# A change to a kernel

A Trainium2 kernel in raw Bass. Each change is traced through the code before it is run; then its result is given, and at the end why.

## The inputs

The reference program's inputs, by name, type and shape:

~~~text
L0_attn_hidden_states: float32 [8, 512, 128]
L0_attn_norm_w: float32 [128]
L0_attn_in_proj_w: float32 [128, 5152]
L0_attn_conv_w: float32 [3072, 4]
L0_attn_conv_b: float32 [3072]
L0_attn_dt_bias: float32 [32]
L0_attn_A_log: float32 [32]
L0_attn_D: float32 [32]
L0_attn_gate_norm_w: float32 [2048]
L0_attn_out_proj_w: float32 [2048, 128]
L0_ffn_ln1_g: float32 [128]
L0_ffn_ln1_b: float32 [128]
L0_ffn_w1: float32 [512, 128]
L0_ffn_b1: float32 [512]
L0_ffn_ln2_g: float32 [512]
L0_ffn_ln2_b: float32 [512]
L0_ffn_w2: float32 [128, 512]
L0_ffn_b2: float32 [128]
~~~

## The kernel

This version passes the check below. Parts that the changes do not touch are left out, as marked.

~~~python
from contextlib import ExitStack
import numpy as np
import concourse.bass as bass
from concourse import mybir
F32 = mybir.dt.float32
F32R = mybir.dt.float32r
BF16 = mybir.dt.bfloat16
ALU = mybir.AluOpType
ACT = mybir.ActivationFunctionType
AX_X = mybir.AxisListType.X
P = 128
NB, S, DM = 8, 512, 128
H, HP, G, NS, KW = 32, 64, 8, 64, 4
DI = H * HP
CH = S // P
NCH = NB * CH
UNITS, R = G // 2, 4
SLOTS = UNITS * R
TILES = 10
CONVS = 6
# ... lines 21 to 24 left out
Z0, X0, B0, C0, DT0 = 0, DI, 2 * DI, 2 * DI + G * NS, 2 * DI + 2 * G * NS
DPROJ = DT0 + H
# ... lines 27 to 95 left out
def build(nc, hid_in, norm_w, in_w, conv_w, conv_b, dt_bias, a_log, d_skip, gnorm_w, out_w,
          ln1_g, ln1_b, w1, b1, ln2_g, ln2_b, w2, b2, out):
    ctx = ExitStack()
    with ctx:
# ... lines 100 to 103 left out
        def sem(name):
            return ctx.enter_context(nc.semaphore(name))
        ident4 = sb("ident4", [P, S])
        ident = ident4[:, 0:P]
        sel = sb("sel", [96, SLOTS, 2 * P], BF16)
# ... lines 109 to 113 left out
        w_out = sb("w_out", [P, SLOTS, DM])
        nw = sb("nw", [P, 1])
        cw = sb("cw", [P, UNITS, CONVS, KW])
        cb_bias = sb("cb_bias", [P, UNITS, CONVS])
        dskip = sb("dskip", [P, SLOTS])
        gnw = sb("gnw", [P, SLOTS])
        dtb = sb("dtb", [P, H])
        alog = sb("alog", [P, H])
        aexp = sb("aexp", [P, 2, H])
# ... lines 123 to 131 left out
        dt_all = sb("dt_all", [P, NCH, H])
        da_parts = sb("da_parts", [96, NB * S], BF16)
        pr_parts = sb("pr_parts", [96, NB * S], BF16)
# ... lines 135 to 143 left out
        chan = sb("chan", [P, 2 * CONVS - 1, S])
# ... lines 145 to 161 left out
        def chan_of(q, t):
            return 0 if t == 0 else 1 + (CONVS - 1) * (q % 2) + t - 1
# ... lines 164 to 172 left out
        raw_w2 = gated[:, :, :, :].rearrange("p a b s -> p (a b s)")[:, 2048:2048 + DPROJ - 4096]
        work = chan[:, :, :].rearrange("p a s -> p (a s)")
        gflat = gated[:, :, :, :].rearrange("p a b s -> p (a b s)")
        gate_flat, cdec_flat = (t.rearrange("p a s -> p (a s)") for t in (gate[:, :, :], cdec[:, :, :]))
        quarter = [gate_flat[:, 0:1024], gate_flat[:, 1024:2048], cdec_flat[:, 0:1024], cdec_flat[:, 1024:2048]]
        xg = [t.rearrange("p (c d) -> p c d", d=DM) for t in quarter]
        wk = [t.rearrange("p a s -> p (a s)") for t in (xdt[:, 0:2, :], xdt[:, 2:4, :], ssum[:, :, :], cbs[:, :, :])] + [gflat[:, 0:1024]]
        stat = gflat[:, 1024:2048]
        bn_in = stat[:, 0:6 * NCH].rearrange("p (c k) -> p c k", k=6)
        mv_in = stat[:, 192:192 + 2 * NCH].rearrange("p (c k) -> p c k", k=2)
        mean, var = mv_in[:, :, 0], mv_in[:, :, 1]
        var_eps, root, newton, r1, r2, r12, res_scale, res_bias = (stat[:, 256 + 32 * i:288 + 32 * i] for i in range(8))
        ones_p = stat[:, 512:640]
        da3 = work[:, 4096:5632].bitcast(BF16).rearrange("p (k b i) -> p k b i", k=3, b=NB)
        pr3 = raw_w[:, 2048:3584].bitcast(BF16).rearrange("p (k b i) -> p k b i", k=3, b=NB)
        xn_cm = (sq, rbs)
        w_dt = raw_w2[:, DT0 - 4096:DT0 - 4096 + H]
        prod = raw_w[:, 1024:2048]
        zeros = bt[:, 0, :]
        da_cols, pr_cols = (t[:, :].rearrange("p (c b i) -> p c b i", c=CH, b=NB) for t in (da_parts, pr_parts))
        w_loaded = [sem(f"w_loaded_{q}") for q in range(UNITS)]
        aux_loaded = sem("aux_loaded")
        w2_loaded = sem("w2_loaded")
        wo_loaded = sem("wo_loaded")
        small_loaded = sem("small_loaded")
        x_loaded = [sem(f"x_loaded_{i}") for i in range(4)]
        consts = sem("consts")
        ident_done = sem("ident_done")
# ... lines 201 to 206 stand in the diff
        in_stats = sem("in_stats")
        in_aggr = sem("in_aggr")
        rstep_v = sem("rstep_v")
        rstep_a = sem("rstep_a")
        xn_done = sem("xn_done")
        xn_t = sem("xn_t")
        xn_copied = sem("xn_copied")
        resid = sem("resid")
        w_norm = sem("w_norm")
        whi = sem("whi")
        wlo = sem("wlo")
        raw_parts = sem("raw_parts")
        raw_parts_v = sem("raw_parts_v")
        da_part = sem("da_part")
        da_rest = sem("da_rest")
        da_third = sem("da_third")
        pr_part = sem("pr_part")
        pr_rest = sem("pr_rest")
        pr_third = sem("pr_third")
        da_moved = sem("da_moved")
        pr_moved = sem("pr_moved")
        dt_mm = sem("dt_mm")
        dt_raw = sem("dt_raw")
        dtstep_v = sem("dtstep_v")
        dtstep_a = sem("dtstep_a")
        pr_t = sem("pr_t")
        wo_scaled = sem("wo_scaled")
# ... lines 234 to 350 left out
        def squares(i, half):
            return result_bank(i, half)[:, 2 * WCOL:2 * WCOL + 4].rearrange("p (c k) -> p c k", k=2)[:, :, 0:1]
        def reach(eng, s, value):
            if value > 0:
                eng.wait_ge(s, value)
        def item(i):
            return 0 <= i < NB
        def tile_sources(q):
            found = []
            bsrc = raw_w2[:, P * q:P * q + P]
            csrc = raw_w2[:, G * NS + P * q:G * NS + P * q + P]
            found.append((0, (bsrc, lambda w: w[:, q, 0, :])))
            found.append((1, (csrc, lambda w: w[:, q, 1, :])))
            for t0, at in ((2, X0), (CONVS, Z0)):
                src = raw_w[:, at + 512 * q:at + 512 * q + 512].rearrange("p (a r d) -> p r a d", a=2, r=R)
                found.append((t0, (src, lambda w, t0=t0: w[:, q, t0:t0 + R, :].rearrange("p r (a d) -> p r a d", a=2))))
            return found
        NSMALL = 2 + 2 * UNITS * 2 + 4 + 4
        def conv_of(b, ci):
            return (sq, rbs)[ci - 4][:, :] if b == 0 and ci in (4, 5) else conv[:, ci % 4, :]
        def misc_position(kind, n, k=0):
            return [j for j, x in enumerate(MISC) if x[0] == n and x[1] == kind][k]
        def misc_of(kind, n, k=0):
            return misc_bank[misc_position(kind, n, k) % 2][:, :]
        block = ctx.enter_context(nc.Block())
        @block.sync
        def _(sp):
# ... lines 378 to 390 stand in the diff
                    half = slice(HP * a, HP * a + HP)
                    for q in range(UNITS):
                        sp.dma_start(cw[half, q, 2:CONVS, :],
                                     conv_w[0:DI].rearrange("(q a r p) k -> q a p r k", q=UNITS, a=2, r=R)[q, a]).then_inc(small_loaded, 16)
                        sp.dma_start(cb_bias[half, q, 2:CONVS],
                                     conv_b[0:DI].rearrange("(q a r p) -> q a p r", q=UNITS, a=2, r=R)[q, a]).then_inc(small_loaded, 16)
                for t, at in ((0, DI), (1, DI + G * NS)):
                    sp.dma_start(cw[:, :, t, :], conv_w[at:at + G * NS].rearrange("(q p) k -> p q k", p=P)).then_inc(small_loaded, 16)
                    sp.dma_start(cb_bias[:, :, t], conv_b[at:at + G * NS].rearrange("(q p) -> p q", p=P)).then_inc(small_loaded, 16)
                sp.dma_start(fg1[:, :], ln1_g.rearrange("(p o) -> p o", o=1)).then_inc(small_loaded, 16)
                for k in range(2):
                    sp.dma_start(fb1[:, k:k + 1], ln1_b.rearrange("(p o) -> p o", o=1)).then_inc(small_loaded, 16)
# ... lines 403 to 408 stand in the diff
                    sp.dma_start(w_out[HP * a:HP * a + HP, R * q:R * q + R, :], src[:, q]).then_inc(wo_loaded, 16)
            for i in range(4):
                sp.wait_ge(xn_done, 8 * i + 8)
                sp.dma_start(xn_dram[:, 8 * i:8 * i + 8, :], raw_t(i)).then_inc(xn_stored, 16)
            with nc.allow_non_contiguous_dma(reason="small parameters"):
                for a in range(2):
                    half = slice(HP * a, HP * a + HP)
                    for q in range(UNITS):
                        sp.dma_start(gnw[half, R * q:R * q + R],
                                     gnorm_w.rearrange("(q a r p) -> q a p r", q=UNITS, a=2, r=R)[q, a]).then_inc(aux_loaded, 16)
                        sp.dma_start(dskip[half, R * q:R * q + R],
                                     d_skip.rearrange("(q a r) -> q a r", q=UNITS, a=2)[q, a:a + 1].broadcast_to([HP, R])).then_inc(aux_loaded, 16)
            for i in range(4):
                sp.wait_ge(resid, 8 * i + 8)
                sp.dma_start(res_dram[:, 8 * i:8 * i + 8, :], xg[i]).then_inc(res_stored, 16)
            for k in range(3):
                if k == 2:
# ... lines 426 to 435 stand in the diff
                    sp.wait_ge(pr_part, k + 1)
                for c in range(CH):
                    sp.dma_start(pr_parts[H * k:H * k + H, NB * P * c:NB * P * c + NB * P],
                                 pr3[H * c:H * c + H, k, :, :].rearrange("p b i -> p (b i)")).then_inc(pr_moved, 16)
            sp.wait_ge(res_stored, 64)
            sp.wait_ge(xn_stored, 64)
            def batch(b):
                if following(b) is not None:
                    if b > 0:
                        sp.wait_ge(xnt_ready, b)
                    sp.dma_start(xn_stage[:, :, :], xn_dram[:, bass.ds((b + 1) * CH, CH), :]).then_inc(staged, 16)
                if not (isinstance(b, int) and b == 0):
                    sp.wait_ge(x1_done, b)
                    sp.dma_start(x1_dram[:, bass.ds((b - 1) * CH, CH), :], r_stage[:, :, :]).then_inc(x1_stored, 16)
                    sp.wait_ge(x1_stored, b * 16)
                sp.dma_start(r_stage[:, :, :], res_dram[:, bass.ds(b * CH, CH), :]).then_inc(res_loaded, 16)
            batch(0)
            for b in range(1, NB - 1):
                batch(b)
            batch(NB - 1)
            sp.wait_ge(silu_done, NB * NCONV)
            sp.dma_start(qw[:, 0, :].rearrange("p (t d) -> p t d", d=DM), w1.rearrange("(t p) d -> p t d", p=P)).then_inc(q_load, 16)
            sp.dma_start(qw[:, 1, :], w2).then_inc(q_load, 16)
            sp.dma_start(b2row[:, :], b2.rearrange("(o h) -> o h", o=1).broadcast_to([P, DM])).then_inc(b2_load, 16)
            def load(i):
                sp.dma_start(fx[i], x1_dram[:, CH * i:CH * i + CH, :]).then_inc(f_loaded[i], 16)
# ... lines 462 to 467 left out
            sp.wait_ge(skipped, NB * SLOTS - 5)
            sp.dma_start(b2beta, ln2_b.rearrange("(o h) -> o h", o=1).broadcast_to([P, HID])).then_inc(rows_load, 16)
            sp.wait_ge(xdt_done, 2 * CH * NB * SLOTS)
            load(2)
            load(3)
            sp.wait_ge(m_done, NB * SLOTS)
            load(4)
            load(5)
            sp.wait_ge(gated_done, NB * SLOTS - 3)
            load(6)
            for i in range(NB):
                sp.wait_ge(f_out, CH * i + CH)
                sp.dma_start(out[i].rearrange("(c p) d -> p c d", p=P), fx[i]).then_inc(f_stored, 16)
            sp.wait_ge(f_stored, 16 * NB)
        @block.gpsimd
        def _(gp):
            gp.memset(ident4[:, :], 0.0).then_inc(consts, 1)
            gp.memset(neghalf[:, :], -0.5).then_inc(consts, 1)
            gp.memset(eps_c[:, :], EPS).then_inc(consts, 1)
            gp.memset(zeros, 0.0).then_inc(consts, 1)
            gp.memset(blockones[:, :], 0.0).then_inc(consts, 1)
            gp.wait_ge(consts, 5)
            i4 = ident4[:, :].rearrange("p (c i) -> p c i", c=CH)
            gp.affine_select(out=i4, in_=i4, compare_op=ALU.not_equal, fill=1.0, base=0,
                             pattern=[[0, CH], [-1, P]], channel_multiplier=1).then_inc(ident_done, 1)
            gp.wait_ge(ident_done, 1)
# ... lines 494 to 503 stand in the diff
                for k, (t0, src) in enumerate(tile_sources(q)):
# ... lines 505 to 520 stand in the diff
                def gate_product():
                    if yy is None:
                        return
                    bb, m = yy
                    v, mr = divmod(m, R)
                    after(gp, gate_done, SLOTS, bb, m)
                    after(gp, skipped, SLOTS, bb, m)
                    gp.tensor_tensor(gated[:, v % 2, mr, :], gated[:, v % 2, mr, :], gate[:, mr, :], ALU.mult).then_inc(gated_done, 1)
                def normalise():
                    if back(b, n, LAG_NORM) is None:
                        return
                    bb, m = back(b, n, LAG_NORM)
                    if b == NB and m >= LATE_M:
                        return
                    v = m // R
                    after(gp, rbc_copied, UNITS, bb, v)
                    after(gp, sq_done, SLOTS, bb, m)
                    gp.tensor_tensor(gated[:, v % 2, m % R, :], gated[:, v % 2, m % R, :], rbs[:, :], ALU.mult).then_inc(normed, 1)
                def decay_product():
                    if back(b, n, LAG_M) is None:
                        return
                    bb, m = back(b, n, LAG_M)
                    mq, mr = divmod(m, R)
                    after(gp, cb_copied, 2 * UNITS, bb, 2 * mq + 1)
                    after(gp, xw_done, NXW * SLOTS, bb, NXW * (m + 1) - 1)
                    gp.tensor_tensor(lm[:, mr, :, :], lm[:, mr, :, :], cbs[:, :, :], ALU.mult).then_inc(m_done, 1)
                def square_sum():
# ... lines 548 to 595 left out
                if not item(i):
                    return
                total = fsq[0][i % 2]
                gp.wait_ge(f_add_v, i + 1)
                for t in range(2, HT):
                    gp.wait_ge(f_sq, HT * i + t + 1)
                    reach(gp, f_add, (HT - 2) * i + t - 2)
                    gp.tensor_tensor(total, total, fsq[t][0], ALU.add).then_inc(f_add, 1)
            def step(i):
                hidden_root(i - 2)
                add_bias(i - 1)
                row_root(i + 2)
                add_squares(i)
            for n in range(SLOTS):
                slot(0, n)
            for b in range(1, NB - 1):
                for n in range(SLOTS):
                    slot(b, n)
            for n in range(SLOTS):
                slot(NB - 1, n)
            for n in range(SLOTS):
                slot(NB, n)
                if n == 2:
                    row_root(0)
                if n == 5:
                    row_root(1)
                for i in POOL_STEPS.get(n, ()):
# ... lines 623 to 628 stand in the diff
                act.wait_ge(rstep_v, ROOT_STEPS[k])
                act.activation(root, var_eps, ACT.Sqrt).then_inc(rstep_a, 1)
            def raw_copy(b):
                act.wait_ge(xn_t, b + 1)
                if b >= 2:
                    act.wait_ge(dt_mm, b - 1)
                act.activation(xn_cm[b % 2][:, :], bank[b % 2][:, :], ACT.Copy).then_inc(xn_copied, 1)
            def scale_weights(q):
                act.wait_ge(w_loaded[q], 16)
                for at in (X0, Z0):
# ... lines 639 to 645 stand in the diff
                fq, t = CONV_ORDER[k]
                act.wait_ge(proj_ready, k + 1)
                act.wait_ge(small_loaded, NSMALL * 16)
                if k >= 4:
# ... lines 650 to 682 stand in the diff
            act.wait_ge(rstep_v, ROOT_ALL)
            for i in range(4):
                for c in range(8):
# ... lines 686 to 691 stand in the diff
            for h in range(2):
                act.wait_ge(pr_t, 4 * h + 4)
                act.activation(da3[:, 0, 4 * h:4 * h + 4, 1:P], bank[2 + h][:, :].rearrange("p (b i) -> p b i", i=P)[:, :, 1:P],
                               ACT.Copy).then_inc(da_part, 1)
            act.wait_ge(da_rest, 2)
# ... lines 697 to 702 stand in the diff
            def expand_root(b, n):
                if back(b, n, LAG_FACTOR) is None:
                    return
                bb, m = back(b, n, LAG_FACTOR)
                v = m // R
                after(act, rstd_done, UNITS, bb, v)
                after(act, rbc_ready, UNITS, bb, v - 1)
                act.activation(rexp[:, :, :], rtok[:, :].unsqueeze(2).broadcast_to([P, 2 * CH, HP]), ACT.Copy).then_inc(rexp_done, 1)
            def slot(b, n):
                q, r = divmod(n, R)
                real = not (isinstance(b, int) and b == NB)
                ssd = back(b, n, LAG_SSD)
                def weigh():
                    if back(b, n, LAG_M) is None:
                        return
                    bb, m = back(b, n, LAG_M)
                    mr = m % R
                    after(act, scanned, 2 * SLOTS, bb, 2 * m + 1)
                    xdt_there(act, bb, m)
                    after(act, s_ready, SLOTS, bb, m - 2)
                    for c in range(CH - 1):
                        for a in range(2):
                            half = slice(HP * a, HP * a + HP)
                            act.activation(xw[:, mr % 2, c, half], xdt[:, mr, P * c + HP * a:P * c + HP * a + HP], ACT.Copy,
                                           scale=lm[:, mr, a, P * c + P - 1:P * c + P]).then_inc(xw_done, 1)
                def convolve():
                    if not real or (b == 0 and n < R):
                        return
                    for t in PLAN[r]:
# ... lines 732 to 734 left out
                        act.activation(conv_of(b, ci), tile_bank(b, n, t)[:, :], ACT.Identity,
                                       scale=cw[:, q, t, KW - 1:KW], bias=cb_bias[:, q, t:t + 1]).then_inc(acc_init, 1)
# ... lines 737 to 753 left out
                def scale_x():
# ... lines 755 to 759 left out
                    for c in range(CH):
                        for a in range(2):
# ... lines 762 to 764 left out
                            act.activation(xdt[:, r, at:at + HP], misc_of("xt", n)[:, at:at + HP], ACT.Copy, scale=dt_h).then_inc(xdt_done, 1)
# ... lines 766 to 779 left out
                def next_high():
# ... lines 781 to 783 left out
                    act.activation(xn_of(xn_hi, following(b)), misc_of("xn", n), ACT.Copy).then_inc(hi_done, 1)
                def copy_variance():
# ... lines 786 to 791 left out
                    act.activation(vtok[:, :], misc_of("var", n)[:, 0:2 * CH], ACT.Identity, scale=1.0 / (DI // G),
                                   bias=eps_c[:, 0:1]).then_inc(var_copied, 1)
                def copy_bt():
# ... lines 795 to 800 left out
                    act.activation(bt[:, :, :], misc_of("bt", n).rearrange("p (c d) -> p c d", c=CH), ACT.Copy).then_inc(bt_copied, 1)
# ... lines 802 to 808 left out
                def copy_cb():
# ... lines 810 to 813 left out
                    for a in range(2):
                        after(act, cb_ready, 2 * UNITS, bb, 2 * v + a)
                        after(act, m_done, SLOTS, bb, m - 1)
                        act.activation(cbs[:, a, :], misc_of("cb", n, a), ACT.Copy).then_inc(cb_copied, 1)
                def copy_factor():
# ... lines 819 to 827 left out
                    act.activation(rbs[:, :], misc_of("rbc", n), ACT.Copy).then_inc(rbc_copied, 1)
# ... lines 829 to 865 left out
            def gelu(i, t):
# ... lines 867 to 871 left out
                act.activation(fge[:, i % 2, t, :], h_bank[t % 2][:, :], ACT.Gelu, scale=qs[:, 12:13],
# ... lines 873 to 878 left out
                    reach(act, f_mm2, i - 1)
                elif t == 1:
                    reach(act, f_add_v, i)
                else:
                    reach(act, f_add, (HT - 2) * (i - 1) + t - 1)
                act.activation(fsq[t][i % 2], fge[:, i % 2, t, :], ACT.Square).then_inc(f_sq, 1)
            def high_rows(i):
                if not item(i):
                    return
                act.wait_ge(f_t, i + 1)
                reach(act, f_mm1, HT * (i - 1))
                act.activation(fhi[i % 2], bank[0][:, :], ACT.Copy, scale=fg1[:, :]).then_inc(f_hi, 1)
            def step(i):
                gelu(i, 0)
                gelu(i, 1)
                high_rows(i + 1)
                hidden_square(i, 0)
                gelu(i, 2)
                hidden_square(i, 1)
                gelu(i, 3)
                if i == 1:
                    expand_root(NB, 9)
                hidden_square(i, 2)
                hidden_square(i, 3)
            for n in range(R):
                slot(0, n)
            act.wait_ge(res_stored, 64)
# ... lines 906 to 915 stand in the diff
                for n in range(SLOTS):
                    slot(b, n)
            for n in range(SLOTS):
                slot(NB - 1, n)
            for n in range(SLOTS):
                slot(NB, n)
                if n == 1:
                    act.wait_ge(q_load, 32)
                    for k in range(2):
                        act.activation(qt[:, k, :], qw[:, k, :], ACT.Abs, accum_out=qs[:, k:k + 1]).then_inc(q_abs, 1)
                if n == 4:
                    act.wait_ge(q_t, 1)
                    act.wait_ge(q_ones, 2)
                    act.activation(w1q[:, :], bank[2][:, :], ACT.Identity, bias=q_magic).then_inc(q_copied, 1)
                if n == 6:
                    for k in range(2):
                        act.wait_ge(q_rows, k + 1)
                        act.activation(qw[:, 0, :], (qw[:, 1, :], qt[:, 1, :])[k], ACT.Copy, accum_out=qs[:, 16 + k:17 + k]).then_inc(q_acc, 1)
                        act.wait_ge(q_acc, k + 1)
                if n == 7:
                    high_rows(0)
                for i in ACT_STEPS.get(n, ()):
                    step(i)
                if n == 7:
                    act.wait_ge(q_t, 2)
                    act.activation(w2x[:, :, 0:DM], bank[3][:, :].rearrange("p (t d) -> p t d", d=DM), ACT.Copy).then_inc(q_copied, 1)
        @block.vector
        def _(dve):
            V = nc.vector
            V.memset(ones_p, 1.0).then_inc(ones_done, 1)
            V.memset(da3[:, :, :, 0:1].rearrange("p k b i -> p (k b) i"), 0.0)
# ... lines 947 to 960 left out
            for k, r in enumerate((r1, r2)):
# ... lines 962 to 968 left out
                if k == 0:
                    dve.wait_ge(col_sum, 1)
                    V.scalar_tensor_tensor(out=w_dt, in0=bank[7][:, 0:H], scalar=-1.0 / DM, in1=w_dt,
# ... lines 972 to 1002 left out
            def slot(b, n):
# ... lines 1004 to 1092 left out
                elif r == 2:
                    taps(0, 2)
                    state_step(0)
                    taps(2, 3)
                    state_step(1)
                    taps(3, 4)
                    chunk_ends()
                    taps(4, 5)
                    state_step(2)
                    taps(5, 6)
                else:
                    state_step(0)
                    taps(0, 1)
                    chunk_ends()
                    taps(1, 2)
                    state_step(1)
                    taps(2, 3)
                    state_step(2)
                if yy is not None:
                    skip()
                if b == NB and n >= LATE_M + LAG_NORM - SLOTS and back(b, n, LAG_NORM) is not None:
                    bb, m = back(b, n, LAG_NORM)
                    v = m // R
                    after(dve, rbc_copied, UNITS, bb, v)
                    after(dve, sq_done, SLOTS, bb, m)
                    V.tensor_tensor(gated[:, v % 2, m % R, :], gated[:, v % 2, m % R, :], rbs[:, :], ALU.mult).then_inc(normed_v, 1)
                if n == XN_SLOT and following(b) is not None:
# ... lines 1120 to 1126 stand in the diff
                V.tensor_tensor(raw3[:, 16 * k:16 * k + 16, :], bank[2 + k][:, :].rearrange("p (c h) -> p c h", h=H),
# ... lines 1128 to 1133 stand in the diff
            series = log1p_series()
            dve.wait_ge(dtstep_a, 1)
            chain(V.tensor_scalar(wk[2], wk[1], -0.5, None, ALU.add))
            chain(V.tensor_scalar(wk[3], wk[2], series[-1], None, ALU.mult))
            for c in series[-2:0:-1]:
                chain(V.scalar_tensor_tensor(out=wk[3], in0=wk[3], scalar=c, in1=wk[2], op0=ALU.add, op1=ALU.mult))
            chain(V.scalar_tensor_tensor(out=wk[3], in0=wk[3], scalar=series[0], in1=wk[1], op0=ALU.add, op1=ALU.mult))
            chain(V.tensor_tensor(dt_all[:, :, :].rearrange("p c h -> p (c h)"), wk[3], wk[0], ALU.add))
            dve.wait_ge(dtstep_a, 2)
            w4 = wk[4].rearrange("p (c h) -> p c h", h=H)
            chain(V.tensor_tensor(w4, dt_all[:, :, :], aexp[:, 0:1, :].broadcast_to([P, NCH, H]), ALU.mult))
            chain(V.scalar_tensor_tensor(out=w4, in0=w4, scalar=200.0, in1=aexp[:, 1:2, :].broadcast_to([P, NCH, H]),
                                         op0=ALU.min, op1=ALU.mult))
            assert step == DT_STEPS, step
            slot(0, 2)
            rest = [wk[k].rearrange("p (b i) -> p b i", b=NB) for k in (2, 3)]
            dve.wait_ge(wlo, 4 * UNITS)
            for h in range(2):
                dve.wait_ge(da_part, h + 1)
                V.tensor_tensor(rest[0][:, 4 * h:4 * h + 4, :], bank[2 + h][:, :].rearrange("p (b i) -> p b i", i=P),
                                da3[:, 0, 4 * h:4 * h + 4, :], ALU.subtract).then_inc(da_rest, 1)
# ... lines 1155 to 1163 stand in the diff
            V.tensor_tensor(pr3[:, 2, :, :], rest[1], pr3[:, 1, :, :], ALU.subtract).then_inc(pr_third, 1)
            dve.wait_ge(res_stored, 64)
            dve.wait_ge(xn_stored, 64)
            dve.wait_ge(aux_loaded, 16 * 4 * UNITS)
            def row_stats(i):
                if not item(i):
                    return
                if i < NB - 1:
                    dve.wait_ge(f_loaded[i], 16)
                else:
                    dve.wait_ge(x1_done, NB)
                reach(dve, f_xn, CH * i)
                for c in range(CH + 1):
                    if c > 0:
                        dve.wait_ge(f_xstats, CH * i + c)
                    if c < CH:
                        V.bn_stats(bn_x[:, c, :], fx[i][:, c, :]).then_inc(f_xstats, 1)
                    if c > 0:
                        V.bn_aggr(mv_x[:, c - 1, :], bn_x[:, c - 1, :]).then_inc(f_xaggr, 1)
            def row_normalise(i):
                if not item(i):
                    return
                dve.wait_ge(f_xr, i + 1)
                reach(dve, f_t, i - 1)
                if i == 0:
                    dve.wait_ge(skipped, NB * SLOTS - R)
                if i == 1:
# ... lines 1191 to 1235 left out
            for n in range(R, SLOTS):
                if n == R + 2:
                    dve.wait_ge(pr_moved, MOVES)
                slot(0, n)
            for b in range(1, NB - 1):
                for n in range(SLOTS):
                    slot(b, n)
# ... lines 1243 to 1280 left out
            for n in range(SLOTS):
                slot(NB - 1, n)
            for n in range(SLOTS):
                slot(NB, n)
# ... lines 1285 to 1309 left out
        def _(pe):
# ... lines 1311 to 1316 left out
            def dt_products(b):
                pe.wait_ge(xn_copied, b + 1)
                pe.wait_ge(wdt_done, 1)
                for c in range(CH):
                    at = H * (CH * (b % 4) + c)
                    last = MM(bank[2 + b // 4][:, at:at + H], xn_cm[b % 2][:, P * c:P * c + P], w_dt, start=True, stop=True)
# ... lines 1323 to 1363 left out
                        break
                if pt == "z":
                    after(pe, gate_done, SLOTS, *who)
                else:
                    after(pe, tap, NTAP, bb, TAP[pn // R, pt, KW - 1])
            def project(b, n, t, who):
                q = n // R
                bb, m = who
                if isinstance(b, int) and b == 0 and n < R:
                    out_b = tile_bank(b, n, t)[:, :]
                else:
                    proj_free(b, proj_position(n, t))
                    out_b = proj_bank[proj_position(n, t) % 2][:, :]
                tile = (m // R, CONVS + m % R) if t == "z" else (q, t)
                wh, wl = w_hi[:, tile[0], tile[1], :], w_lo[:, tile[0], tile[1], :]
                if (q, t) == CONV_ORDER[0]:
                    after(pe, lo_done, 1, b, 0)
                hi, lo = xn_of(xn_hi, bb), xn_of(xn_lo, bb)
                MM(out_b, wh, hi, start=True, stop=False)
                MM(out_b, wh, lo, start=False, stop=False)
                MM(out_b, wl, hi, start=False, stop=True).then_inc(z_ready if t == "z" else proj_ready, 1)
            def spread(bb, m, k):
                i = 3 * m + k
                pm, pk = divmod(i - 2, 3)
                if pk < 2:
                    after(pe, scanned, 2 * SLOTS, bb, 2 * pm + pk)
                else:
                    after(pe, cdec_done, SLOTS, bb, pm)
                if isinstance(bb, int) and (bb, m, k) == (0, 0, 0):
                    pe.wait_ge(da_moved, MOVES)
                    pe.wait_ge(sel_done, 3 * UNITS)
                    pe.wait_ge(pr_scan, NB)
                if (bb, m, k) == (0, 0, 2):
                    pe.wait_ge(pr_moved, MOVES)
                first = (0, P, HP)[k]
                MM(bc_bank[i % 2][:, :].rearrange("p (c i) -> p c i", c=CH), sel[:, m, first:first + P],
                   (pr_cols if k == 2 else da_cols)[:, :, bb, :], start=True, stop=True).then_inc(bc_ready, 1)
            def slot(b, n):
                q, r = divmod(n, R)
                real = not (isinstance(b, int) and b == NB)
                ssd = back(b, n, LAG_SSD)
                ahead = back(b, n + 1, LAG_SSD)
                yy = back(b, n, LAG_Y)
                if isinstance(b, int) and (b, n) == (0, R):
                    pe.wait_ge(tap, NTAP // UNITS)
                def transposes():
                    if ssd is None:
                        return
                    bb, m = ssd
                    mq, mr = divmod(m, R)
                    after(pe, silu_done, NCONV, bb, CONV_ORDER.index((mq, 2 + mr)))
                    misc_free(b, n, "xt")
                    for c in range(CH):
                        last = TR(misc_of("xt", n)[:, P * c:P * c + P], chan[:, chan_of(mq, 2 + mr), P * c:P * c + P], ident)
                    last.then_inc(xt_ready, 1)
                def tiles():
                    if real:
                        for t in PLAN[r]:
                            project(b, n, t, (b, n))
                def states():
                    st = back(b, n, LAG_STATE)
# ... lines 1425 to 1436 left out
                def out_product():
# ... lines 1438 to 1444 left out
                    if m == 0:
                        after(pe, x1_done, 1, bb, -1)
                        pe.wait_ge(wo_scaled, SLOTS)
                    for c in range(CH):
                        tok = slice(P * c, P * c + P)
                        last = MM(out_bank[:, tok], gated[:, (m // R) % 2, m % R, tok], w_out[:, m, :],
# ... lines 1451 to 1640 left out
                pe.wait_ge(x_loaded[b // 2], 16)
                if b >= 2:
                    pe.wait_ge(xn_copied, b - 1)
                for c in range(CH):
                    last = TR(bank[b % 2][:, P * c:P * c + P], xg[b // 2][:, CH * (b % 2) + c, :], ident)
                last.then_inc(xn_t, 1)
            raw_transposes(0)
            raw_transposes(1)
            pe.wait_ge(w_norm, 1)
            pe.wait_ge(ones_done, 1)
            MM(bank[7][:, 0:H], ones_p, w_dt, start=True, stop=True).then_inc(col_sum, 1)
            for b in range(2, NB):
                raw_transposes(b)
                dt_products(b - 2)
                if b == 6:
                    pe.wait_ge(xn_done, CH)
                    for c in range(CH):
                        last = TR(bank[6][:, P * c:P * c + P], raw_t(0)[:, c, :], ident)
                    last.then_inc(xn0_t, 1)
            dt_products(NB - 2)
            dt_products(NB - 1)
            pe.wait_ge(wlo, 4)
            for n in range(R):
                for t in PLAN[n]:
                    project(0, n, t, (0, n))
            pe.wait_ge(dtstep_a, 3)
            pe.wait_ge(dt_raw, 2)
# ... lines 1668 to 1673 stand in the diff
                slot(0, n)
            for b in range(1, NB - 1):
                for n in range(SLOTS):
                    slot(b, n)
            for n in range(SLOTS):
                slot(NB - 1, n)
            for n in range(SLOTS):
                slot(NB, n)
                if n == 2:
                    pe.wait_ge(q_abs, 2)
                    pe.wait_ge(q_ones, 1)
                    pe.wait_ge(gate_done, NB * SLOTS - 2)
                    MM(bank[0][:, 0:2], ones, qs[:, 0:2], start=True, stop=True).then_inc(q_tot, 1)
                if n == 4:
                    pe.wait_ge(q_one, 1)
                    pe.wait_ge(cdec_done, NB * SLOTS)
                    for t in range(HT):
                        last = TR(bank[2][:, P * t:P * t + P], qt[:, 0, P * t:P * t + P], ident)
                    last.then_inc(q_t, 1)
                if n == 5:
                    pe.wait_ge(q_copied, 1)
                    for t in range(HT):
                        last = MM(bank[3][:, 2 * t:2 * t + 2], w1q[:, P * t:P * t + P].bitcast(F32), fb1[:, :], start=True, stop=True)
                    last.then_inc(q_b1, 1)
                if n == 6:
                    row_transposes(0)
                for i in PE_STEPS.get(n, ()):
# ... lines 1701 to 1727 left out
~~~

## The check

Each version is built for the chip and then run in the instruction-level simulator with its race detector on. The run must end, and the outputs must be finite and agree with the reference within bounds. A version can fail by a data race, a semaphore race, a deadlock, NaN or inf, wrong values, a read of memory that it has not written, or a refusal by the build. The simulator fills memory that was never written with NaN and refuses most reads of bytes that still belong to an earlier tile.

## Change 1, to the kernel above

~~~diff
--- before.py
+++ after.py
@@ -201,6 +201,8 @@
         sel_done = sem("sel_done")
         ones_done = sem("ones_done")
         warm = sem("warm")
+        wdt_loaded = sem("wdt_loaded")
+        sel_copied = sem("sel_copied")
         col_sum = sem("col_sum")
         wdt_done = sem("wdt_done")
         xn0_t = sem("xn0_t")
@@ -378,13 +380,12 @@
             x_v = hid_in.rearrange("b (c p) d -> p (b c) d", p=P)
             for i in range(4):
                 sp.dma_start(xg[i], x_v[:, 8 * i:8 * i + 8, :]).then_inc(x_loaded[i], 16)
-            sp.dma_start(raw_w2, in_w[:, 4096:DPROJ]).then_inc(w2_loaded, 16)
+            sp.dma_start(raw_w2[:, 0:DT0 - 4096], in_w[:, 4096:DT0]).then_inc(w2_loaded, 16)
             w_v, raw_v = (t.rearrange("p (k f) -> p k f", k=2) for t in (in_w[:, 0:4096], raw_w))
             def load_unit(q):
                 sp.dma_start(raw_v[:, :, 512 * q:512 * q + 512], w_v[:, :, 512 * q:512 * q + 512]).then_inc(w_loaded[q], 16)
             load_unit(0)
             with nc.allow_non_contiguous_dma(reason="small parameters"):
-                sp.dma_start(nw[:, :], norm_w.rearrange("(p o) -> p o", o=1)).then_inc(w2_loaded, 16)
                 sp.dma_start(dtb[:, :], dt_bias.rearrange("(o h) -> o h", o=1).broadcast_to([P, H])).then_inc(small_loaded, 16)
                 sp.dma_start(alog[:, :], a_log.rearrange("(o h) -> o h", o=1).broadcast_to([P, H])).then_inc(small_loaded, 16)
                 for a in range(2):
@@ -403,6 +404,9 @@
                 sp.dma_start(b1p[:, :], b1.rearrange("(t p) -> p t", p=P)).then_inc(small_loaded, 16)
             for q in range(1, UNITS):
                 load_unit(q)
+            sp.wait_ge(sel_done, UNITS)
+            for k in (1, 2):
+                sp.dma_start(sel[32 * k:32 * k + 32, :, :], sel[0:32, :, :]).then_inc(sel_copied, 16)
             for a in range(2):
                 src = out_w.rearrange("(q a r p) d -> a p q r d", q=UNITS, a=2, r=R)[a]
                 for q in range(UNITS):
@@ -426,10 +430,10 @@
                     sp.wait_ge(da_third, 1)
                 else:
                     sp.wait_ge(da_part, 2 + k)
-                for c in range(CH):
+                for c in range(CH if k < 2 else 2):
                     sp.dma_start(da_parts[H * k:H * k + H, NB * P * c:NB * P * c + NB * P],
                                  da3[H * c:H * c + H, k, :, :].rearrange("p b i -> p (b i)")).then_inc(da_moved, 16)
-            for k in range(3):
+            for k in (1, 2):
                 if k == 2:
                     sp.wait_ge(pr_third, 1)
                 else:
@@ -494,10 +498,10 @@
             for a in range(2):
                 gp.memset(blockones[HP * a:HP * a + HP, a:a + 1], 1.0).then_inc(consts, 1)
                 gp.wait_ge(consts, 6 + a)
-            gp.memset(sel[:, :, :], 0.0).then_inc(consts, 1)
+            gp.memset(sel[0:32, :, :], 0.0).then_inc(consts, 1)
             gp.wait_ge(consts, 8)
-            def select_rows(k, q):
-                part = sel[32 * k:32 * k + 32, :, :].rearrange("k (q r) (a c) -> k q r a c", r=R, a=2)
+            def select_rows(q):
+                part = sel[0:32, :, :].rearrange("k (q r) (a c) -> k q r a c", r=R, a=2)
                 gp.affine_select(out=part[:, q], in_=part[:, q], compare_op=ALU.not_equal, fill=1.0, base=-8 * q,
                                  pattern=[[-1, R], [-4, 2], [0, P]], channel_multiplier=1).then_inc(sel_done, 1)
             def low_weights(q):
@@ -505,16 +509,10 @@
                     gp.wait_ge(whi, 4 * q + k + 1)
                     gp.tensor_tensor(src[1](w_lo), src[0], src[1](w_hi).bitcast(F32), ALU.subtract).then_inc(wlo, 1)
             for q in range(UNITS):
-                select_rows(0, q)
+                select_rows(q)
             gp.wait_ge(sel_done, UNITS)
-            low_weights(0)
-            for k in (1, 2):
-                gp.wait_ge(wlo, 4 * k)
-                for q in range(UNITS):
-                    select_rows(k, q)
-                gp.wait_ge(sel_done, UNITS * (k + 1))
-                low_weights(k)
-            low_weights(3)
+            for q in range(UNITS):
+                low_weights(q)
             def slot(b, n):
                 q, r = divmod(n, R)
                 yy = back(b, n, LAG_SUM)
@@ -623,6 +621,9 @@
                     step(i)
         @block.scalar
         def _(act):
+            with nc.allow_non_contiguous_dma(reason="small parameters"):
+                act.dma_start(nw[:, :], norm_w.rearrange("(p o) -> p o", o=1)).then_inc(wdt_loaded, 16)
+                act.dma_start(w_dt, in_w[:, DT0:DPROJ]).then_inc(wdt_loaded, 16)
             act.wait_ge(consts, 3)
             act.activation(root[:, 0:8], eps_c[:, :], ACT.Sqrt).then_inc(warm, 1)
             def take_root(k):
@@ -639,7 +640,7 @@
                     src = raw_w[:, at + 512 * q:at + 512 * q + 512]
                     act.activation(src, src, ACT.Copy, scale=nw[:, :]).then_inc(w_norm, 1)
             def high_weights(q):
-                act.wait_ge(w_norm, 2 * q + 3)
+                act.wait_ge(w_norm, 2 * q + 4)
                 for t0, src in tile_sources(q):
                     act.activation(src[1](w_hi), src[0], ACT.Copy).then_inc(whi, 1)
             def start_tile(k):
@@ -650,33 +651,32 @@
                     act.wait_ge(dt_mm, NB)
                 act.activation(conv_of(0, k), bank[FIRST_BANKS[k]][:, :], ACT.Identity,
                                scale=cw[:, fq, t, KW - 1:KW], bias=cb_bias[:, fq, t:t + 1]).then_inc(acc_init, 1)
-            act.wait_ge(w2_loaded, 32)
-            act.activation(raw_w2, raw_w2, ACT.Copy, scale=nw[:, :]).then_inc(w_norm, 1)
+            act.wait_ge(wdt_loaded, 32)
+            act.activation(w_dt, w_dt, ACT.Copy, scale=nw[:, :]).then_inc(w_norm, 1)
             for b in range(4):
                 raw_copy(b)
+            act.wait_ge(w2_loaded, 16)
+            act.activation(raw_w2[:, 0:DT0 - 4096], raw_w2[:, 0:DT0 - 4096], ACT.Copy, scale=nw[:, :]).then_inc(w_norm, 1)
+            raw_copy(4)
             take_root(0)
-            raw_copy(4)
+            scale_weights(0)
             take_root(1)
-            scale_weights(0)
             raw_copy(5)
             high_weights(0)
             raw_copy(6)
             act.wait_ge(xn0_t, 1)
             act.activation(xn_hi[:, 0, :], bank[6][:, :], ACT.Copy).then_inc(hi_done, 1)
             raw_copy(7)
+            for k in range(CONVS):
+                start_tile(k)
             scale_weights(1)
-            start_tile(0)
             act.wait_ge(dt_raw, 3)
             act.activation(wk[1], wk[0], ACT.Abs).then_inc(raw_parts, 1)
             act.wait_ge(raw_parts, 1)
             act.activation(wk[1], wk[1], ACT.Exp, scale=-1.0).then_inc(dtstep_a, 1)
-            start_tile(1)
-            start_tile(2)
             act.wait_ge(dt_aux, 2)
             act.activation(aexp[:, :, :], aexp[:, :, :], ACT.Exp).then_inc(dtstep_a, 1)
             high_weights(1)
-            for k in range(3, CONVS):
-                start_tile(k)
             for q in range(2, UNITS):
                 scale_weights(q)
                 high_weights(q)
@@ -686,6 +686,10 @@
                     k = 8 * i + c
                     act.activation(xg[i][:, c, :], xg[i][:, c, :], ACT.Identity, scale=res_scale[:, k:k + 1],
                                    bias=res_bias[:, k:k + 1]).then_inc(resid, 1)
+            act.wait_ge(wo_loaded, 16 * 2 * UNITS)
+            act.wait_ge(aux_loaded, 16 * 4 * UNITS)
+            for k in range(SLOTS):
+                act.activation(w_out[:, k, :], w_out[:, k, :], ACT.Copy, scale=gnw[:, k:k + 1]).then_inc(wo_scaled, 1)
             act.wait_ge(dtstep_v, DT_STEPS)
             act.activation(wk[4], wk[4], ACT.Exp, scale=-1.0).then_inc(dtstep_a, 1)
             rest = [wk[k].rearrange("p (b i) -> p b i", b=NB) for k in (2, 3)]
@@ -697,6 +701,14 @@
             act.activation(da3[:, 1, :, 1:P], rest[0][:, :, 1:P], ACT.Copy).then_inc(da_part, 1)
             act.wait_ge(pr_scan, NB)
             act.activation(pr3[:, 0, :, :], prod.rearrange("p (b i) -> p b i", b=NB), ACT.Copy).then_inc(pr_part, 1)
+            act.wait_ge(pr_part, 1)
+            for c in range(CH):
+                act.dma_start(pr_parts[0:H, NB * P * c:NB * P * c + NB * P],
+                              pr3[H * c:H * c + H, 0, :, :].rearrange("p b i -> p (b i)")).then_inc(pr_moved, 16)
+            act.wait_ge(da_third, 1)
+            for c in (2, 3):
+                act.dma_start(da_parts[2 * H:3 * H, NB * P * c:NB * P * c + NB * P],
+                              da3[H * c:H * c + H, 2, :, :].rearrange("p b i -> p (b i)")).then_inc(da_moved, 16)
             act.wait_ge(pr_rest, 1)
             act.activation(pr3[:, 1, :, :], rest[1], ACT.Copy).then_inc(pr_part, 1)
             act.wait_ge(xn_stored, 64)
@@ -906,10 +918,6 @@
             act.wait_ge(da_moved, MOVES)
             act.wait_ge(pr_third, 1)
             slot(0, R)
-            act.wait_ge(wo_loaded, 16 * 2 * UNITS)
-            act.wait_ge(aux_loaded, 16 * 4 * UNITS)
-            for k in range(SLOTS):
-                act.activation(w_out[:, k, :], w_out[:, k, :], ACT.Copy, scale=gnw[:, k:k + 1]).then_inc(wo_scaled, 1)
             for n in range(R + 1, SLOTS):
                 slot(0, n)
             for b in range(1, NB - 1):
@@ -1120,7 +1128,6 @@
                     after(dve, hi_done, 1, b, 1)
                     V.tensor_tensor(xn_of(xn_lo, following(b)), misc_of("xn", n), xn_of(xn_hi, following(b)).bitcast(F32),
                                     ALU.subtract).then_inc(lo_done, 1)
-            slot(0, 0)
             raw3 = wk[0].rearrange("p (c h) -> p c h", h=H)
             for k in range(2):
                 dve.wait_ge(dt_mm, 4 * k + 4)
@@ -1128,6 +1135,7 @@
                                 r12[:, 16 * k:16 * k + 16].unsqueeze(2).broadcast_to([P, 16, H]), ALU.mult).then_inc(dt_raw, 1)
             dve.wait_ge(dt_raw, 2)
             V.tensor_tensor(raw3, raw3, dtb[:, :].unsqueeze(1).broadcast_to([P, NCH, H]), ALU.add).then_inc(dt_raw, 1)
+            slot(0, 0)
             slot(0, 1)
             dve.wait_ge(raw_parts, 1)
             chain(V.tensor_scalar(wk[0], wk[0], 0.0, None, ALU.max))
@@ -1155,9 +1163,9 @@
                 for b in range(4 * h, 4 * h + 4):
                     V.tensor_tensor_scan(prod[:, P * b:P * b + P], bank[2 + h][:, P * (b % 4):P * (b % 4) + P], zeros[:, :], 1.0,
                                          ALU.mult, ALU.add).then_inc(pr_scan, 1)
-            slot(0, 3)
             dve.wait_ge(da_part, 3)
             V.tensor_tensor(da3[:, 2, :, 1:P], rest[0][:, :, 1:P], da3[:, 1, :, 1:P], ALU.subtract).then_inc(da_third, 1)
+            slot(0, 3)
             dve.wait_ge(pr_part, 1)
             V.tensor_tensor(rest[1], prod.rearrange("p (b i) -> p b i", b=NB), pr3[:, 0, :, :], ALU.subtract).then_inc(pr_rest, 1)
             dve.wait_ge(pr_part, 2)
@@ -1668,6 +1676,7 @@
             for b in range(NB):
                 last = TR(bank[2 + b // 4][:, P * (b % 4):P * (b % 4) + P], wk[4][:, P * b:P * b + P], ident).then_inc(pr_t, 1)
             pe.wait_ge(wlo, 4 * UNITS)
+            pe.wait_ge(sel_copied, 32)
             spread(0, 0, 0)
             spread(0, 0, 1)
             for n in range(R, SLOTS):
~~~

### Trace

1. The diff, hunk by hunk.
- New semaphores `wdt_loaded` and `sel_copied`.
- SP: `raw_w2` load cut to columns 0 to 1023; the `nw` load is removed.
- SP: after the unit loads, a wait on `sel_done` and two DMAs copying `sel[0:32]` to partitions 32-63 and 64-95.
- SP: `da_parts` moves cut to two for k = 2; `pr_parts` moves run for k = 1, 2 only.
- Pool: `sel` memset and selects on partitions 0-31 only; `low_weights` for all q follows.
- ACT: DMAs for `nw` and `w_dt`; `high_weights` waits 2q+4; the raw scale is split in two; `start_tile` calls are grouped; `w_out` scaling moves earlier; six moves are issued from ACT.
- DVE: `slot(0, 0)` and `slot(0, 3)` move later.
- PE: `pe.wait_ge(sel_copied, 32)` before `spread(0, 0, 0)`.

2. Weight columns. DI = 2048, G*NS = 512, so DT0 = 4096 + 1024 = 5120 and DPROJ = 5152. SP fills `raw_w2[:, 0:1024]`; ACT fills `w_dt`, which is `raw_w2` columns 1024 to 1055. The two are disjoint and together give the old range. `tile_sources` reads columns P*q and 512 + P*q, at most 1023. Does anything scale `w_dt` before both its bytes and `nw` land? `act.wait_ge(wdt_loaded, 32)` needs the full count of both DMAs, the only ones on that semaphore, so no partial mixture reaches 32. `raw_w2` has its own `w2_loaded` at 16. The Trainium skill's DMA page says that a DMA's full count of 16 means its data has landed. This closes.

3. `w_norm` counts. Now `w_dt` gives 1, the other raw columns give 2, `scale_weights(0)` gives 3 and 4, and unit 1 gives 5 and 6. `high_weights(q)` waits 2q+4: 4 for q = 0, 6 for q = 1, 10 for q = 3. Total increments are 2 + 8 = 10. PE's `pe.wait_ge(w_norm, 1)` precedes a matmul on `w_dt`, which is what increment 1 now covers. The printed waits are consistent.

4. ACT order. Could grouping the six `start_tile` calls block a producer they need? `start_tile(k)` waits `proj_ready` k+1 and, for k >= 4, `dt_mm` NB. PE reaches `project` after `dt_products(NB - 1)`, which needs `xn_copied` 8, and ACT has issued `raw_copy(7)` by then. PE then waits `wlo` 4, from Pool's `low_weights(0)`, which needs `whi` 4 from `high_weights(0)`, also earlier on ACT. `small_loaded` comes from SP DMAs before SP's new wait. No printed backward edge appears. The choice of banks in `FIRST_BANKS` is left out.

5. DVE order. `slot(0, 0)` now follows the third `dt_raw`. That chain needs `dt_mm` 4 and 8, which PE supplies before any projection. ACT's `act.wait_ge(dt_raw, 3)` is therefore met no later than before. `slot(0, 3)` now follows `da_third`, whose printed wait `da_part` 3 comes from ACT, and ACT gets there through `da_rest`. The body of the slot is partly left out, but no printed line makes that ACT chain wait for slot 3.

6. Moves. For `da_moved`: SP issues 4 + 4 + 2, ACT issues 2 (c = 2, 3 with k = 2), 12 DMAs in all, as before (3 * CH = 12). For `pr_moved`: ACT issues 4 with k = 0, SP issues 8, again 12. Destination ranges: ACT's `da_parts[2 * H:3 * H]` with c = 2, 3 is disjoint from SP's c = 0, 1. ACT waits `pr_part` 1 before reading `pr3[.., 0]`, so the DMA does not overtake the activation; it waits `da_third` 1 before part 2. SP's `pr_part` wait for k = 1 is 2 and for k = 2 is `pr_third`. These totals match the old ones, so a wait for MOVES stays reachable.

7. `w_out` scaling. It now waits `wo_loaded` 16*8 and `aux_loaded` 16*16 after the `resid` loop on ACT. SP issues the `w_out` loads after the `sel` copies, then waits `xn_done` up to 32 before the aux loads. The aux loads come before SP waits `resid`. The producer of `xn_done` is left out; no printed line makes it depend on `wo_scaled`. This gives no finding.

8. The `sel` path. Pool: `gp.memset(sel[0:32, :, :], 0.0)`, then `gp.wait_ge(consts, 8)`, then
`for q in range(UNITS): select_rows(q)`, each `.then_inc(sel_done, 1)`. UNITS = G // 2 = 4, so q = 0, 1, 2, 3 bring `sel_done` to 1, 2, 3, 4. `gp.wait_ge(sel_done, UNITS)` passes at 4. SP's `sp.wait_ge(sel_done, UNITS)` passes at 4 as well; the two copies then bring `sel_copied` to 32. The source partitions 0-31 are fully set, and the destinations are 32-95, the other two thirds of the 96-row tile. Does PE read `sel` only after the copies? `pe.wait_ge(sel_copied, 32)` stands before `spread(0, 0, 0)`, so the read is ordered.

9. Who else waits on `sel_done`? In `spread`, under `if isinstance(bb, int) and (bb, m, k) == (0, 0, 0):`, stand `pe.wait_ge(da_moved, MOVES)` and `pe.wait_ge(sel_done, 3 * UNITS)`. The threshold is 12. No hunk touches `spread`: the last PE hunk only adds the `sel_copied` line near `spread(0, 0, 0)`. Before the change, Pool ran `select_rows(0, q)`, `select_rows(1, q)` and `select_rows(2, q)` for four q each, 12 increments, matching the threshold. After it, the printed increments total 4. The SP copies increment `sel_copied`, a different semaphore.

10. Could an unseen increment fill the gap of 8? The old code has `gp.wait_ge(sel_done, UNITS * (k + 1))`, at 8 and 12, meaning "all selects so far"; the printed selects supply exactly those counts, so other increments would have broken that meaning. The left-out lines are unchanged by the diff. Nothing printed supports more than 4.

11. Is the wait really executed? The PE stream calls `spread(0, 0, 0)` with Python integers before its `for n in range(R, SLOTS)` loop, so the branch is taken. `da_moved` can arrive (step 6), then PE stops at `sel_done` 12 with the value at 4. The wait sits in PE's own stream, so `spread`'s matmul and all of PE's slots never issue, `bc_ready` never rises from it, and the output products never run. ACT, DVE and Pool in turn stop in later slots, and SP stops in its batch or store waits. The end of the kernel, `sp.wait_ge(f_stored, 16 * NB)`, is not reached.

12. Weighing. Steps 2 to 7 close on the printed lines, with bank choices and slot bodies left out. The failure of steps 9 to 11 does not depend on timing: a threshold of 12 against 4 increments holds on every schedule. A data race earlier in the reordered start is possible only through unseen lines. The forecast is that PE waits for ever at `pe.wait_ge(sel_done, 3 * UNITS)` and the run does not end.

Verdict before the run: it deadlocks (chance of passing: 3 in 100).

### Result

The version deadlocked.

~~~text
DeadlockException: Deadlock detected!
simulate(): machine quiescent with 17 timeline(s) still parked — deadlock:
  core 0 I-11554: parked on SemWait { wait: SyncWait { sync_type: semaphore, id: 114, ant_name: Some("sel_done"), wait_mode: sem_ge_imm, wait_value: Some(12), wait_reg: None }, receive_overhead_ns: 12 }
  core 0 I-158: parked on SemWait { wait: SyncWait { sync_type: semaphore, id: 151, ant_name: Some("xnt_ready"), wait_mode: sem_ge_imm, wait_value: Some(1), wait_reg: None }, receive_overhead_ns: 0 }
  core 0 I-2130: parked on SemWait { wait: SyncWait { sync_type: semaphore, id: 149, ant_name: Some("proj_ready"), wait_mode: sem_ge_imm, wait_value: Some(7), wait_reg: None }, receive_overhead_ns: 4 }
  core 0 I-298: parked on SemWait { wait: SyncWait { sync_type: semaphore, id: 164, ant_name: Some("cb_copied"), wait_mode: sem_ge_imm, wait_value: Some(2), wait_reg: None }, receive_overhead_ns: 8 }
  core 0 I-7556: parked on SemWait { wait: SyncWait { sync_type: semaphore, id: 170, ant_name: Some("bc_ready"), wait_mode: sem_ge_imm, wait_value: Some(1), wait_reg: None }, receive_overhead_ns: 7 }
[cut]
~~~

## Trying a fix

Steps 9 to 11 found it: the message shows `sel_done` parked at wait_value 12, the `3 * UNITS` in `spread`, against four increments; `bc_ready` 1 waits behind it. The repair must expect `UNITS`; `sel_copied` 32 covers the copied rows. No other printed `sel_done` wait is stale.

~~~diff
--- before.py
+++ after.py
@@ -1400,5 +1400,5 @@
                 if isinstance(bb, int) and (bb, m, k) == (0, 0, 0):
                     pe.wait_ge(da_moved, MOVES)
-                    pe.wait_ge(sel_done, 3 * UNITS)
+                    pe.wait_ge(sel_done, UNITS)
                     pe.wait_ge(pr_scan, NB)
                 if (bb, m, k) == (0, 0, 2):
~~~

Four selects now satisfy PE's wait, and the preceding `sel_copied` wait at 32 covers both copies, so `spread` can read all 96 rows. No count or space grows. The parked `proj_ready` 7 and `xnt_ready` 1 suggest that the reordered start has run through, and later slots are unchanged. The remaining risk is a race or wrong value that the stop hid in left-out lines; it looks smaller than the chance of passing. Chance of passing: 85 in 100.

The patched version passed the check.

The run confirms that the lower threshold ends the deadlock and that no second fault shows in the check; the patched version was not run on a chip. The patch cures the fault: `UNITS` is the full count of the selects, and the unchanged `sel_copied` wait still orders both copies before `spread` reads `sel`. It gives up no part of the change. No run tested each hunk alone. The forecast's remark on left-out lines was a guess.

## Why change 1 failed

The rule comes from the code: a `wait_ge` above the total of all increments never passes. Before the change Pool ran `select_rows` for three k and four q, which supplied exactly the count that `spread` expected, and that protected the read of all 96 rows. Now the rows from 32 on are counted on `sel_copied`. A chip would hang too: the hang page of the Trainium skill lists an unsatisfiable semaphore wait among the usual causes.

The trace in hindsight. Steps 8, 9 and 11 decided it, and they hold. Steps 4 to 7 rested partly on left-out lines (`FIRST_BANKS`, slot bodies, the value of `MOVES`, the producer of `xn_done`). The patched version, which alters only one threshold on PE, passes the check, so the reordered start, the move counts and the split weight loads hold together in the simulator; that pass settles nothing about a chip. The possible early race weighed in step 12 is not in the patched version as far as that check sees.

To carry over. When a change removes some of a semaphore's increments, whether or not other work is counted on another semaphore in their place, list every wait on the first one, on all engines and in functions that the diff does not touch, and compare each threshold with the new total.
